# A change to a kernel

A Trainium2 kernel in Tile for eight cores. Each change is traced through the code before it is run; then its result is given, and at the end why.

## The inputs

From the reference program:

~~~python
kernel_name = 'mk_early_fusion_d1_tok_img1024_r4_38bcdd'
~~~

The reference program's inputs, by name, type and shape, before any split over the cores:

~~~text
x: bfloat16 [64, 3, 84, 84]
txt: bfloat16 [64, 77, 256]
L0_tok_W: bfloat16 [768, 256]
L0_attn_Wq: bfloat16 [256, 256]
L0_attn_Wk: bfloat16 [256, 256]
L0_attn_Wv: bfloat16 [256, 256]
L0_attn_gq: bfloat16 [16]
L0_attn_gk: bfloat16 [16]
L0_attn_Wo: bfloat16 [256, 256]
L0_attn_bo: bfloat16 [256]
L0_attn_ln_w: bfloat16 [256]
L0_attn_ln_b: bfloat16 [256]
L0_ffn_Wg: bfloat16 [256, 8]
L0_ffn_W1: bfloat16 [8, 256, 1024]
L0_ffn_b1: bfloat16 [8, 1024]
L0_ffn_W2: bfloat16 [8, 1024, 256]
L0_ffn_b2: bfloat16 [8, 256]
~~~

## The kernel

This version passes the check below. Parts that the changes do not touch are left out, as marked.

~~~python
import concourse.bass as bass
import concourse.tile as tile
from concourse import mybir
BF = mybir.dt.bfloat16
F16 = mybir.dt.float16
F32 = mybir.dt.float32
I32 = mybir.dt.int32
U32 = mybir.dt.uint32
ALU = mybir.AluOpType
ACT = mybir.ActivationFunctionType
AX = mybir.AxisListType
NB, T, NI, NT, D = 8, 102, 25, 77, 256
E, F, CAP = 8, 1024, 3264
GROUPS = [(0, 2), (2, 5), (5, 8)]
EPS = 1e-5
THRESH, SHARP = 0.29514, 15.0
SL = 128
Q = 4
def input_shard_spec():
    m = ("core_a", "core_b", "hbm")
    return {"x": (m, None, None, None), "txt": (m, None, None)}
def kernel(tc, ins, outs):
    nc = tc.nc
    V, S, G, PE, SP = nc.vector, nc.scalar, nc.gpsimd, nc.tensor, nc.sync
    x, txt, out = ins["x"], ins["txt"], outs[0]
    PSUM = bass.MemoryType.PSUM
    from contextlib import ExitStack
    es = ExitStack()
    with es:
        cp = es.enter_context(tc.tile_pool(name="const", bufs=1))
        wk = es.enter_context(tc.tile_pool(name="work", bufs=2))
        psp = es.enter_context(tc.tile_pool(name="psp", bufs=4, space=PSUM))
        BANKS = {"ps": 3, "av": 2, "yp": 2, "lg": 1}
        def ps(name, shape=(128, 512), dt=F32, tag="ps"):
            return psp.tile(list(shape), dt, name=name, tag=tag, bufs=BANKS[tag])
        def after(later, earlier):
            tc.add_manual_dep(later.ins, earlier.ins.name,
                              mybir.DependencyInfo(mybir.DependencyClass.NoSync, mybir.DependencyReason.DATA),
                              reason="accumulation groups share a bank")
        def spin(n):
            jp = ps("spin", tag="yp")
            for _ in range(n):
                PE.matmul(jp[:], lhsT=ident[:], rhs=wraw["Wq"][:].rearrange("p k d -> p (k d)"), start=True, stop=True)
        def behind(later, earlier, why):
            tc.add_manual_dep(later.ins, earlier.ins.name,
                              mybir.DependencyInfo(mybir.DependencyClass.Sync, mybir.DependencyReason.DATA), reason=why)
        ET = mybir.EngineType
# ... lines 48 to 50 left out
        pre_p = early.enter_context(tc.tile_pool(name="early", bufs=1))
        xs = pre_p.tile([96, 5, 4, 84], BF, name="xs")
# ... lines 53 to 55 left out
        Ht = pre_p.tile([NT, NB, D], BF, name="Ht")
        SP.dma_start(out=Ht[:], in_=txt[:, :, :].rearrange("b t d -> t b d"))
        wraw = {}
        for n in ("Wq", "Wk", "Wv", "Wo"):
            wraw[n] = cp.tile([128, 2, D], BF, name="r" + n)
        sv = cp.tile([128, 128], BF, name="sv")
# ... lines 62 to 65 left out
        ones = cp.tile([128, 128], BF, name="ones")
        G.memset(ones[:], 1.0)
        half = cp.tile([128, 8], F32, name="half")
        V.memset(half[:], -0.5)
        warm = cp.tile([1, 1], F32, name="warm")
        S.activation(warm[:], half[0:1, 0:1], ACT.Gelu)
        ident = cp.tile([128, 128], BF, name="ident")
# ... lines 73 to 76 left out
        tw = pre_p.tile([128, 6, D], BF, name="tw")
        G.dma_start(out=tw[:], in_=ins["L0_tok_W"][:, :].rearrange("(k p) d -> p k d", p=128))
        H = cp.tile([128, NB, D], F32, name="H")
        bo = cp.tile([128, D], BF, name="bo")
        wg = cp.tile([128, 2, E], BF, name="wg")
        b2T = cp.tile([128, E, 2], F32, name="b2T")
        W1 = cp.tile([128, E, 2, F], BF, name="W1")
        W2 = cp.tile([128, E, 8, D], BF, name="W2")
        b1r = cp.tile([128, E, 2, 128], BF, name="b1r")
        xp = pre_p.tile([96, 4, 400], BF, name="xp")
        scr = nc.dram_tensor("patch_scr", [600, 256], BF)
# ... lines 88 to 93 left out
        un = pre_p.tile([128, 5, 256], BF, name="un")
        und = SP.dma_start(out=un[:120, :, :], in_=scr[:, :].rearrange("(a p) i -> p a i", p=120))
        upper = cp.tile([128, 128], BF, name="upper")
        hsel = cp.tile([128, 8], BF, name="hsel")
        htmp = cp.tile([128, 8], BF, name="htmp")
# ... lines 99 to 102 left out
        hall = pre_p.tile([32, 4, 128], BF, name="hall")
        hall2 = pre_p.tile([32, 4, 128], BF, name="hall2")
# ... lines 105 to 109 left out
        pk = pre_p.tile([32, 2, 16], F32, name="pk")
        G.affine_select(out=pk[:], in_=ones[:32, :32].rearrange("p (j k) -> p j k", j=2), pattern=[[-1, 2], [-2, 16]],
                        compare_op=ALU.is_equal, fill=0.0, base=0, channel_multiplier=1)
        gv2 = cp.tile([2, 128], BF, name="gv2")
        G.dma_start(out=gv2[0:1, :], in_=ins["L0_attn_gq"][:].unsqueeze(0).unsqueeze(0).broadcast_to([1, 8, 16]))
        G.dma_start(out=gv2[1:2, :], in_=ins["L0_attn_gk"][:].unsqueeze(0).unsqueeze(0).broadcast_to([1, 8, 16]))
        cb = cp.tile([128, 1], F32, name="cb")
# ... lines 117 to 119 left out
        iof = cp.tile([128, 128], F32, name="iof")
        G.iota(iof[:], pattern=[[1, 128]], base=0, channel_multiplier=0, allow_small_or_imprecise_dtypes=True)
        ioe = cp.tile([128, E], F32, name="ioe")
        G.iota(ioe[:], pattern=[[SL, E]], base=0, channel_multiplier=0, allow_small_or_imprecise_dtypes=True)
        io16 = cp.tile([128, 128], F16, name="io16")
        G.tensor_scalar(io16[:], iof[:], -1000.0, 1.0, op0=ALU.add, op1=ALU.mult)
        onf = pre_p.tile([128, T], F32, name="onf")
        G.memset(onf[:], 1.0)
        shf = pre_p.tile([128, T], F32, name="shf")
        G.affine_select(out=shf[:], in_=onf[:], pattern=[[-1, T]], compare_op=ALU.is_equal, fill=0.0,
                        base=NI, channel_multiplier=1)
        shi = pre_p.tile([128, 4, NI], F32, name="shi")
        G.affine_select(out=shi[:], in_=onf[:, :NI].unsqueeze(1).broadcast_to([128, 4, NI]), pattern=[[-32, 4], [-1, NI]],
                        compare_op=ALU.is_equal, fill=0.0, base=0, channel_multiplier=1)
        trif = cp.tile([128, 8, 8], F32, name="trif")
        G.affine_select(out=trif[:], in_=onf[:, :64].rearrange("p (a b) -> p a b", a=8), pattern=[[1, 8], [-1, 8]],
                        compare_op=ALU.is_gt, fill=0.0, base=0, channel_multiplier=0)
        bsel = cp.tile([128, 4, SL], BF, name="bsel")
        G.affine_select(out=bsel[:], in_=ones[:].unsqueeze(1).broadcast_to([128, 4, SL]), pattern=[[-1, 4], [0, SL]],
                        compare_op=ALU.is_equal, fill=0.0, base=0, channel_multiplier=1)
        row0 = cp.tile([128, 128], BF, name="row0")
        G.affine_select(out=row0[:], in_=ones[:], pattern=[[0, 128]], compare_op=ALU.is_equal, fill=0.0,
                        base=0, channel_multiplier=1)
        RW = 3 * T + 128
        ress = [cp.tile([128, RW], F16, name=f"res{j}") for j in range(8)]
        for t_ in ress:
            G.memset(t_[:, 4 * T:], 0.0)
        GR = [{"gi": gi, "b0": b0, "nb": b1 - b0} for gi, (b0, b1) in enumerate(GROUPS)]
        acc = cp.tile([128, 24], BF, name="acc")
        V.memset(acc[:], 0.0)
        for gd in GR:
            gd["x2"] = cp.tile([128, gd["nb"], D], BF, name=f"x2_{gd['gi']}")
            G.memset(gd["x2"][96:128], 0.0)
            gd["pm"] = cp.tile([128, gd["nb"], 8], F32, name=f"pm_{gd['gi']}")
            G.memset(gd["pm"][96:128], 0.0)
            gd["n"] = cp.tile([1, 12], I32, name=f"n32_{gd['gi']}")
            for j, c_ in enumerate((1, SL, 4, 2)):
                G.memset(gd["n"][:, 8 + j:9 + j], c_)
        sc2 = cp.tile([128, NB, 2], F32, name="sc2")
# ... lines 159 to 170 left out
        def lnln(mv, rows, nb, tag, res, eng=V):
            ab = wk.tile([128, 2, nb], F32, name="ab", tag=tag + "ab")
# ... lines 173 to 177 left out
            y = wk.tile([128, 2 * nb], F32, name="rs_y", tag=tag + "y")
# ... lines 179 to 181 left out
            else:
                t = wk.tile([128, 2 * nb], F32, name="rs_t", tag=tag + "t")
                ti = wk.tile([128, 2 * nb], I32, name="rs_i", tag=tag + "i")
# ... lines 185 to 195 left out
            sc = wk.tile([128, nb], F32, name="sc", tag=tag + "sc")
# ... lines 197 to 201 left out
        def drain(*gens):
            gens = list(gens)
            while gens:
                for g in list(gens):
                    if next(g, "end") == "end":
                        gens.remove(g)
        x1T = cp.tile([128, 2, NB, T], BF, name="x1T")
        qp = cp.tile([128, 2, 2, NB, T], BF, name="qp")
        kk = cp.tile([128, 2, NB, T], BF, name="kk")
        def qkproj(cs, cols, nb, half, t0, w, rawt, sqt, sq):
            for c in cs:
                i, m = c // 2, c % 2
                pt = ps("qk")
                for k in range(2):
                    PE.matmul(pt[:, :cols], lhsT=wqk[:, k, i, 128 * m:128 * m + 128], rhs=x1T[:, k, half:half + nb, t0:t0 + w],
                              start=k == 0, stop=k == 1)
                S.activation(rawt[:, c, :], pt[:, :cols], ACT.Identity, bias=bqk[:, c:c + 1])
                sq.tensor_tensor(sqt[:, c, :], rawt[:, c, :], rawt[:, c, :], op=ALU.mult)
                yield
        def invnorm(ss, rows, n, tag, res):
            y = pre_p.tile([128, n], F32, name="in_y", tag=tag + "y")
            t = pre_p.tile([128, n], F32, name="in_t", tag=tag + "t")
            ti = pre_p.tile([128, n], I32, name="in_i", tag=tag + "i")
            rn = pre_p.tile([128, n], BF, name="rn", tag=tag + "rn")
# ... lines 226 to 238 left out
        stt_ = wk.tile([128, NB, 6], F32, name="stt_", tag="stt_")
        mvt = wk.tile([128, NB, 2], F32, name="mvt", tag="mvt")
        sct_ = cp.tile([128, NB], F32, name="sct_")
        rawt = [pre_p.tile([128, 4, Q * NT], BF, name=f"raw{q}") for q in range(2)]
        sqt = [pre_p.tile([128, 4, Q * NT], BF, name=f"sq{q}") for q in range(2)]
        x1p, rnt, lt = {}, [[], []], [[], []]
        def text_stats(q):
            for b in range(Q * q, Q * q + Q):
                V.bn_stats(stt_[:NT, b, :], Ht[:, b, :])
                yield
            for b in range(Q * q, Q * q + Q):
                V.bn_aggr(mvt[:NT, b, :], stt_[:NT, b, :])
                yield
        def text_ln(q, eng):
            return lnln(mvt[:, Q * q:Q * q + Q, :], NT, Q, f"lt{q}", lt[q], eng)
        def text_x1(q):
            V.tensor_copy(sct_[:NT, Q * q:Q * q + Q], lt[q][1][:NT, :])
            x1p[q] = ps("x1p", (128, 2, Q, 128), BF)
            for bb in range(Q):
                b = Q * q + bb
                x1 = wk.tile([128, D], BF, name="x1", tag="x1", bufs=4)
                V.tensor_scalar(x1[:NT], Ht[:, b, :], mvt[:NT, b, 0:1], lt[q][0][:NT, Q + bb:Q + bb + 1], op0=ALU.subtract, op1=ALU.mult)
                for m in range(2):
                    PE.transpose(x1p[q][:, m, bb, :NT], x1[:NT, 128 * m:128 * m + 128], ident[:NT, :NT])
        def text_x1T(q):
            for m in range(2):
                S.copy(x1T[:, m, Q * q:Q * q + Q, NI:T], x1p[q][:, m, :, :NT])
        def text_qk(q, cs, sq):
            return qkproj(cs, Q * NT, Q, Q * q, NI, NT, rawt[q], sqt[q], sq)
        def text_ss(q):
            sst = ps("sst", tag="lg")
            for bb in range(Q):
                for c in range(4):
                    o0 = 32 * bb + 8 * c
                    PE.matmul(sst[:NT, o0:o0 + 8], lhsT=sqt[q][:, c, NT * bb:NT * bb + NT], rhs=hsel[:], start=True, stop=True)
            return invnorm(sst[:NT, :128], NT, 128, f"it{q}", rnt[q])
        def text_rnT(q):
            tp = ps("rnp", (128, Q, 256), BF)[:32]
            for bb in range(Q):
                PE.transpose(tp[:, bb, :NT], rnt[q][0][:NT, 32 * bb:32 * bb + 32], ident[:NT, :NT])
            rnT = wk.tile([32, Q, NT], BF, name="rnT", tag="rnT")
            S.copy(rnT[:], tp[:, :, :NT])
            return rnT
        def text_norm(q, rnT, vs, pool=(4, 5)):
            for v in vs:
# ... lines 284 to 287 left out
                if v in pool:
                    rs_ = wk.tile([128, Q * NT], BF, name="rs_", tag="rs_", bufs=3)
# ... lines 290 to 294 left out
        def smalls():
            par = pre_p.tile([32, 2], F32, name="par")
            V.reduce_sum(par[:], pk[:], axis=AX.X)
            yield
            for v in range(6):
                if v < 4:
                    V.tensor_scalar(hrow[:, v, :], hall2[:, v // 2, :], par[:, v % 2:v % 2 + 1], None, op0=ALU.mult)
                else:
                    V.tensor_copy(hrow[:, v, :], hall2[:, v - 2, :])
                yield
        def gates():
            gps = ps("gps", (128, 1024), BF)
            PE.transpose(gps[:, :2], gv2[:, :], ident[:2, :2])
            gT = cp.tile([128, 2], F32, name="gT")
            V.tensor_copy(gT[:], gps[:, :2])
            yield
            for i in range(2):
                for m in range(2):
                    V.tensor_scalar(gsel[:, i, m, 16 * i + 8 * m:16 * i + 8 * m + 8], hsel[:], gT[:, i:i + 1], None, op0=ALU.mult)
                    yield
        hrow = cp.tile([32, 6, 128], BF, name="hrow")
        gsel = cp.tile([128, 2, 2, 32], BF, name="gsel")
        V.memset(gsel[:], 0.0)
        unT = pre_p.tile([128, 2, NB, 96], BF, name="unT")
# ... lines 319 to 321 left out
        vT = cp.tile([128, 4], F32, name="vT")
        S.copy(vT[:], vps[:, :4])
        lnb = cp.tile([128, 2], BF, name="lnb")
        S.copy(lnb[:], vps[:, 2:4])
        S.copy(b2T[:].rearrange("p e m -> p (e m)"), vps[:, 4:20])
        wqk = cp.tile([128, 2, 2, D], BF, name="wqk")
# ... lines 328 to 339 left out
        bqk = cp.tile([128, 4], F32, name="bqk")
# ... lines 341 to 354 left out
        for hf in range(2):
            tp = ups[hf]
            for a in range(5):
                PE.transpose(tp[:, 120 * a:120 * a + 120], un[:120, a, 128 * hf:128 * hf + 128], ident[:120, :120])
            (V.tensor_copy if hf == 0 else S.copy)(unT[:, hf, :, :75], tp[:, :600].rearrange("p (b u) -> p b u", b=NB))
        drain(qk0)
        spin(3)
        sti = wk.tile([128, 2, 6], F32, name="sti", tag="sti")
        mvi = wk.tile([128, 2, 2], F32, name="mvi", tag="mvi")
# ... lines 364 to 386 left out
        nmi = wk.tile([128, 1], F32, name="nmi", tag="nmi")
        V.scalar_tensor_tensor(nmi[:], mvi[:, 1, 0:1], -1.0, ri[:, 3:4], op0=ALU.mult, op1=ALU.mult)
        for q in range(2):
            x1 = wk.tile([128, D], BF, name="x1i", tag="x1i")
# ... lines 391 to 400 left out
        rawi = pre_p.tile([128, 4, NB * NI], BF, name="rawi")
        sqi = pre_p.tile([128, 4, NB * NI], BF, name="sqi")
        drain(qkproj(range(4), NB * NI, NB, 0, 0, NI, rawi, sqi, V))
        drain(lni)
        ssi = ps("ssi", tag="lg")
# ... lines 406 to 414 left out
        def H_img(bs):
            for b in bs:
                S.copy(H[0:NI, b, :], emb[b // Q][32 * (b % Q):32 * (b % Q) + NI, :D])
# ... lines 418 to 420 left out
        rnTi = wk.tile([32, 200], BF, name="rnTi", tag="rnTi")
# ... lines 422 to 424 left out
        for v in (0, 1, 4, 2, 3, 5):
            c = v // 2 if v < 4 else v - 2
            rb = ps("rbi")
            PE.matmul(rb[:, :NB * NI], lhsT=hrow[:, v, :], rhs=rnTi[:], start=True, stop=True)
            o = (qp[:, v // 2, v % 2, :, :] if v < 4 else kk[:, v - 4, :, :])[:, :, 0:NI]
            V.tensor_tensor(o, rb[:, :NB * NI].rearrange("p (b t) -> p b t", b=NB),
                            rawi[:, c, :].rearrange("p (b t) -> p b t", b=NB), op=ALU.mult)
        def v_scale(q):
            sps = ps("sps", tag="lg")
            PE.matmul(sps[:T, 0:Q], lhsT=shf[:NT, :], rhs=sct_[:NT, Q * q:Q * q + Q], start=True, stop=False, skip_group_check=True)
            for bb in range(Q):
                PE.matmul(sps[:NI, bb:bb + 1], lhsT=shi[:, bb, :], rhs=sci[:, q:q + 1],
                          start=False, stop=bb == Q - 1, skip_group_check=True)
            V.tensor_copy(sc2[:T, Q * q:Q * q + Q, 1], sps[:T, :Q])
# ... lines 439 to 456 left out
        cnt = cp.tile([128, 17], F32, name="cnt")
        V.memset(cnt[:], 0.0)
        top = cp.tile([1, 8], F32, name="top")
        V.memset(top[:], 0.0)
        mv2 = cp.tile([128, NB, 2], F32, name="mv2")
        def stage2(b):
            gt = wk.tile([128, 2, 16], F32, name="gt", tag="gt", bufs=3)
            gv = wk.tile([128, D], BF, name="gv", tag="gv", bufs=3)
# ... lines 465 to 496 left out
            coll = wk.tile([128, D], BF, name="coll", tag="coll")
# ... lines 498 to 503 left out
            cT = wk.tile([128, 2, T], BF, name="cT", tag="cT")
# ... lines 505 to 510 left out
            st2 = wk.tile([128, 6], F32, name="st2", tag="st2")
            V.bn_stats(st2[:T, :], H[:T, b, :])
            V.bn_aggr(mv2[:T, b, :], st2[:T, :])
        def onehot(gd, ep):
            for e in (2 * ep, 2 * ep + 1):
                for i in range(gd["nb"]):
                    V.tensor_scalar(gd["S"][:, i, e, :], io16[:, :SL], gd["pm"][:, i, e:e + 1], None, op0=ALU.is_equal)
        def stage3(gd):
            gi, b0, nb, x2, pm, n32 = (gd[n] for n in ("gi", "b0", "nb", "x2", "pm", "n"))
            a2 = wk.tile([128, nb], F32, name="a2", tag="a2")
            V.tensor_scalar(a2[:T], mv2[:T, b0:b0 + nb, 1], EPS, None, op0=ALU.add)
            r2 = wk.tile([128, nb], F32, name="r2", tag="r2")
            G.tensor_tensor(r2[:T], a2[:T], half[:T, :nb], op=ALU.pow)
            yield
            nm = wk.tile([128, nb], F32, name="nm", tag="nm")
            V.scalar_tensor_tensor(nm[:T], mv2[:T, b0:b0 + nb, 0], -1.0, r2[:T], op0=ALU.mult, op1=ALU.mult)
            lgp = ps("lgp", tag="lg")
            x2T = wk.tile([128, nb, 2, T], BF, name="x2T", tag="x2T", bufs=1)
# ... lines 529 to 548 left out
            lg = wk.tile([128, nb, 8], F32, name="lg", tag="lg")
            S.copy(lg[:T].rearrange("p b e -> p (b e)"), lgp[:T, :8 * nb])
            mx = wk.tile([128, nb, 8], F32, name="mx", tag="mx")
            ix = wk.tile([128, nb, 8], U32, name="ix", tag="ix")
# ... lines 553 to 556 left out
            mk = cp.tile([128, nb, 24], BF, name=f"mk_{gi}")
# ... lines 558 to 577 left out
            Sm = late.tile([128, nb, E, SL], BF, name="S_", tag="S_")
# ... lines 579 to 581 left out
            lp = cp.tile([128, nb, 24], F32, name=f"lp_{gi}")
# ... lines 583 to 587 left out
            if gi < len(GROUPS) - 1:
                row = wk.tile([128, nb, 8], F32, name="row", tag="row")
                V.tensor_tensor(row[:T], lp[:T, :, 16:24], ioe[:T].unsqueeze(1).broadcast_to([T, nb, 8]), op=ALU.add)
                idf = wk.tile([128, 2, nb], F32, name="idf", tag="idf")
                rw = wk.tile([128, nb, 8], F32, name="rw", tag="rw")
# ... lines 593 to 595 left out
                idx = cp.tile([128, 2, nb], U32, name=f"idx_{gi}")
                gd["idx"] = idx
                V.tensor_scalar(idx[:T], idf[:T], float(E * SL - 1), None, op0=ALU.min)
            d = wk.tile([128, nb, 8], F32, name="d", tag="d")
            V.tensor_tensor(d[:T], mx[:T, :, 0:1].broadcast_to([T, nb, 8]), lg[:T], op=ALU.subtract)
            th = wk.tile([128, nb, 8], F32, name="th", tag="th")
            S.activation(th[:T], d[:T], ACT.Tanh, scale=0.5)
            nu = wk.tile([128, nb, 8], F32, name="nu", tag="nu")
# ... lines 604 to 607 left out
            z = wk.tile([128, nb], F32, name="z", tag="z")
            V.reduce_sum(z[:T], nu[:T], axis=AX.X)
            V.tensor_tensor(nu[:T], nu[:T], mk[:T, :, 8:16], op=ALU.mult)
            w12 = cp.tile([128, 2, nb], F32, name=f"w12_{gi}")
# ... lines 612 to 617 left out
        def exchange():
            thr = cp.tile([128, 16], F32, name="thr")
# ... lines 620 to 624 left out
            call = cp.tile([128, 8, 17], F32, name="call")
# ... lines 626 to 630 left out
            pre = cp.tile([128, 8, 16], F32, name="pre")
            big = cp.tile([1, 2], F32, name="big")
            V.reduce_max(big[:, 0:1], call[0:1, :, 16], axis=AX.X)
            flag = cp.tile([1, 1], I32, name="flag")
# ... lines 635 to 638 left out
            off = cp.tile([128, 8], F32, name="off")
# ... lines 640 to 643 left out
        def experts(gd):
            gi, nb, x2, Sm = gd["gi"], gd["nb"], gd["x2"], gd["S"]
            gd["ydr"] = nc.dram_tensor(f"y_rows{gi}", [E * SL, D], BF)
# ... lines 647 to 671 left out
            def dispatch(ep):
# ... lines 673 to 684 left out
                xe = late.tile([128, 2, 2, SL], BF, name="xe", tag="xe")
                for e2 in range(2):
                    r = shp[ET.DVE, 2 * ep + e2]
                    V.tensor_copy(xe[:, e2, :, :].shape_from_register(r), dp[:, e2, :, :].shape_from_register(r))
                xes[ep] = xe
            def layer1(e):
                hT = hTs[state.setdefault("hn", 0) % 3]
                state["hn"] += 1
                hs[e] = hT
                for a in range(2):
                    hp = ps("hp", (128, 4, SL))
                    PE.matmul(hp[:].shape_from_register(shp["PE4", e]), lhsT=b1r[:, e, a, :],
                              rhs=bsel[:].shape_from_register(shp["PE4", e]), start=True, stop=False, skip_group_check=True)
                    for f in range(4):
                        for m in range(2):
                            PE.matmul(hp[:, f, :].shape_from_register(shp[ET.PE, e]),
                                      lhsT=W1[:, e, m, 128 * (4 * a + f):128 * (4 * a + f) + 128],
                                      rhs=xes[e // 2][:, e % 2, m, :].shape_from_register(shp[ET.PE, e]),
                                      start=False, stop=(f == 3 and m == 1), skip_group_check=True)
                    r = shp[ET.Activation, e]
                    S.activation(hT[:, 4 * a:4 * a + 4, :].shape_from_register(r), hp[:].shape_from_register(r), ACT.Gelu)
            def layer2(e):
                ep, e2 = e // 2, e % 2
                if e2 == 0:
                    ys[ep] = ps("yp", (128, 2, 2, SL), tag="yp")
                    yTs[ep] = yTt[state.setdefault("yn", 0) % 2]
                    state["yn"] += 1
                yp = ys[ep]
                for m in range(2):
                    for f in range(8):
                        mi = PE.matmul(yp[:, e2, m, :].shape_from_register(shp[ET.PE, e]), lhsT=W2[:, e, f, 128 * m:128 * m + 128],
                                       rhs=hs[e][:, f, :].shape_from_register(shp[ET.PE, e]), start=f == 0, stop=f == 7)
                        if f == 0 and "ylast" in state:
                            after(mi, state["ylast"])
                    state["ylast"] = mi
                r = shp["DVE1", e]
                for m in range(2):
                    V.tensor_scalar(yTs[ep][:, e2, m, :].shape_from_register(r), yp[:, e2, m, :].shape_from_register(r),
                                    b2T[:, e, m:m + 1], None, op0=ALU.add)
            def turn(ep):
                tp = ps("yt", (128, 2, 512), BF)
                for e2 in range(2):
                    for m in range(2):
                        PE.transpose(tp[:, e2, 128 * m:128 * m + 128], yTs[ep][:, e2, m, :], ident[:])
                y = late.tile([128, 2, D], BF, name="y", tag="y" if gi < len(GROUPS) - 1 else f"yl{ep}", bufs=2 if gi < len(GROUPS) - 1 else 1)
                if gi < len(GROUPS) - 1:
                    S.copy(y[:], tp[:, :, :D])
                    SP.dma_start(out=gd["ydr"][256 * ep:256 * ep + 256, :].rearrange("(e s) d -> s e d", e=2), in_=y[:])
                else:
                    for h in range(2):
                        S.activation(y[:, h, :], tp[:, h, :D], ACT.Copy, scale=gd["ws"][:, 2 * ep + h:2 * ep + h + 1])
                gd.setdefault("y", []).append(y)
            dispatch(0)
            for e in range(E + 2):
                if e % 2 == 0 and e // 2 + 1 < 4 and gi < len(GROUPS) - 1:
                    onehot(gd, e // 2 + 1)
                if e < E:
                    layer1(e)
                    if e % 2 == 0 and e // 2 + 1 < 4:
                        dispatch(e // 2 + 1)
                if e % 2 == 1 and e >= 3:
                    turn((e - 3) // 2)
                if 0 < e <= E:
                    layer2(e - 1)
                yield
        def weights(gd):
            gi, b0, nb = gd["gi"], gd["b0"], gd["nb"]
            mk, lp, w12, thr = gd["mk"], gd["lp"], gd["w12"], state["thr"]
            kf = cp.tile([128, nb, 16], F32, name=f"kf{gi}")
            gd["kf"] = kf
            V.tensor_tensor(kf[:T], lp[:T, :, 0:16], thr[:T].unsqueeze(1).broadcast_to([T, nb, 16]), op=ALU.is_lt)
            V.tensor_tensor(kf[:T], kf[:T], mk[:T, :, 0:16], op=ALU.mult)
            for kk_ in range(2):
                V.tensor_tensor(kf[:T, :, 8 * kk_:8 * kk_ + 8], kf[:T, :, 8 * kk_:8 * kk_ + 8],
                                w12[:T, kk_, :].unsqueeze(2).broadcast_to([T, nb, 8]), op=ALU.mult)
            wt = cp.tile([128, nb, 2], F32, name=f"wt{gi}")
            gd["wt"] = wt
            V.reduce_sum(wt[:T], kf[:T].rearrange("p b (k e) -> p b k e", k=2), axis=AX.X)
            if gi == len(GROUPS) - 1:
                wf = cp.tile([128, nb, 8], BF, name="wf")
                V.tensor_tensor(wf[:T], kf[:T, :, 0:8], kf[:T, :, 8:16], op=ALU.add)
                wsp = ps("wsp", tag="lg")
                last = None
                for e in range(E):
                    for i in range(nb):
                        mi = PE.matmul(wsp[:, e:e + 1], lhsT=gd["S"][:T, i, e, :], rhs=wf[:T, i, e:e + 1], start=i == 0, stop=i == nb - 1)
                        if i == 0 and last is not None:
                            after(mi, last)
                        last = mi
                ws = cp.tile([128, E], F32, name="ws")
                V.tensor_copy(ws[:], wsp[:, :E])
                gd["ws"] = ws
        def store(gd, fins, pool=None):
            b0, nb = gd["b0"], gd["nb"]
            ev = [(pool or evp).tile([128, 8, D], BF, name="ev", tag=f"ev{i}") for i in range(nb)]
            with tc.collective(replica_groups=[list(range(8))], shared_outs=[t_[:T] for t_ in ev], sems=nb) as cc:
                for i in range(nb):
                    cc.remote_dma_broadcast_einops(ev[i][:T], fins[i], remote_sem=cc.sems[i], repeat="R p f -> S p R f")
                for i in range(nb):
                    cc.wait_inc(cc.sems[i], 16, acquire=[ev[i][:T]])
            ov = out[:, :, :].rearrange("(r b) t d -> t r b d", r=8)
            for i in range(nb):
                SP.dma_start(out=ov[0:96, :, b0 + i, :], in_=ev[i][0:96])
                (S if gd["gi"] == len(GROUPS) - 1 else G).dma_start(out=ov[96:T, :, b0 + i, :], in_=ev[i][96:T])
        def combine(gd):
            gi, b0, nb = gd["gi"], gd["b0"], gd["nb"]
            wt, idx = gd["wt"], gd["idx"]
            fins = []
            for i in range(nb):
                fin = late.tile([128, D], BF, name="fin", tag=f"fin{i}")
                hy = late.tile([128, D], F32, name="hy", tag="hy")
                for kk_ in range(2):
                    yk = late.tile([128, D], BF, name="yk", tag=f"yk{kk_}", bufs=3)
                    G.indirect_dma_start(out=yk[:T, :], out_offset=None, in_=gd["ydr"][:, :],
                                         in_offset=bass.IndirectOffsetOnAxis(ap=idx[:T, kk_, i:i + 1], axis=0))
                    V.scalar_tensor_tensor(hy[:T] if kk_ == 0 else fin[:T, :], yk[:T, :], wt[:T, i, kk_:kk_ + 1],
                                           H[:T, b0 + i, :] if kk_ == 0 else hy[:T], op0=ALU.mult, op1=ALU.add)
                fins.append(fin[:T, :])
            store(gd, fins)
        def slots_T(gd):
            gd["ST"] = []
            for i in range(gd["nb"]):
                sp = ps("swp", (128, E, 128), BF)
                for e in range(E):
                    PE.transpose(sp[:, e, :T], gd["S"][:T, i, e, :], ident[:T, :T])
                ST = late.tile([128, E, T], BF, name="ST", tag=f"ST{i}", bufs=1)
                (V.tensor_copy if i % 2 == 0 else S.copy)(ST[:], sp[:, :, :T])
                gd["ST"].append(ST)
        def combine_last(gd):
            ops = [ps("op", tag="av" if i < 2 else "lg") for i in range(gd["nb"])]
            for e in range(E):
                for i in range(gd["nb"]):
                    PE.matmul(ops[i][:T, :D], lhsT=gd["ST"][i][:, e, :], rhs=gd["y"][e // 2][:, e % 2, :], start=e == 0, stop=e == E - 1)
                    if i == gd["nb"] - 1 and e < E - 1:
                        yield
            fins = []
            for i in range(gd["nb"]):
                fin = late.tile([128, D], BF, name="fin", tag=f"fin{i}")
                V.tensor_tensor(fin[:T, :], ops[i][:T, :D], H[:T, gd["b0"] + i, :], op=ALU.add)
                fins.append(fin[:T, :])
            store(gd, fins)
        def dense(dp_):
            for gd in GR:
                nb, b0 = gd["nb"], gd["b0"]
                n = nb * T
                wd = dp_.tile([128, 3, E], F32, name="wd", tag="wd")
                V.tensor_tensor(wd[:T, :nb], gd["kf"][:T, :, 0:8], gd["kf"][:T, :, 8:16], op=ALU.add)
                tp = ps("xdp", (128, nb, 2, 128), BF)
                for i in range(nb):
                    for m in range(2):
                        PE.transpose(tp[:, i, m, :T], gd["x2"][:T, i, 128 * m:128 * m + 128], ident[:T, :T])
                xd = dp_.tile([128, 2, 3, T], BF, name="xd", tag="xd")
                V.tensor_copy(xd[:, :, :nb, :].rearrange("p m b t -> p b m t"), tp[:, :, :, :T])
                ac = dp_.tile([128, 3, D], F32, name="ac", tag="ac")
                V.tensor_copy(ac[:T, :nb], H[:T, b0:b0 + nb, :])
                b2 = dp_.tile([1, E, D], BF, name="b2", tag="b2")
                SP.dma_start(out=b2[:], in_=ins["L0_ffn_b2"][:, :].unsqueeze(0))
                for e in range(E):
                    hd = dp_.tile([128, 8, 3 * T], BF, name="hd", tag="hd")
                    for f in range(8):
                        hp = ps("hd_")
                        PE.matmul(hp[:, :n], lhsT=b1r[:, e, f // 4, :], rhs=bsel[:, f % 4, 0:1].broadcast_to([128, n]), start=True, stop=False)
                        for m in range(2):
                            PE.matmul(hp[:, :n], lhsT=W1[:, e, m, 128 * f:128 * f + 128],
                                      rhs=xd[:, m, :nb, :].rearrange("p b t -> p (b t)"), start=False, stop=m == 1)
                        S.activation(hd[:, f, :n], hp[:, :n], ACT.Gelu)
                    for i in range(nb):
                        yp = ps("yd", tag="av")
                        PE.matmul(yp[:T, :D], lhsT=row0[0:1, :T], rhs=b2[:, e, :], start=True, stop=False)
                        for f in range(8):
                            PE.matmul(yp[:T, :D], lhsT=hd[:, f, T * i:T * i + T], rhs=W2[:, e, f, :], start=False, stop=f == 7)
                        V.scalar_tensor_tensor(ac[:T, i, :], yp[:T, :D], wd[:T, i, e:e + 1], ac[:T, i, :], op0=ALU.mult, op1=ALU.add)
                fins = []
                for i in range(nb):
                    fin = dp_.tile([128, D], BF, name="find", tag=f"fin{i}")
                    V.tensor_copy(fin[:T], ac[:T, i, :])
                    fins.append(fin[:T, :])
                store(gd, fins, dp_)
        def step(g, n=1):
            for _ in range(n):
                if next(g, "end") == "end":
                    return False
            return True
        att = [stage2(b) for b in range(NB)]
        rt_ = [stage3(gd) for gd in GR]
        ex = [experts(gd) for gd in GR]
        plan = {0: ("t", "t"), 1: ("", "t"), 2: ("t", "t"), 3: ("t r0", "r0"), 4: ("r0", "r0"), 5: ("r0", "x0 r0"),
                6: ("x0 r1", "x0 r1"), 7: ("x0 r1", "x0 r1"), 8: ("x0 r1", "x0 r1"), 9: ("x0 r2", "x0 r2")}
        def fill(r, part):
            if r < 6:
                spin(2 if part == 0 else 2)
            for w in plan.get(r, ("", ""))[part].split():
                step(t1 if w == "t" else (rt_ if w[0] == "r" else ex)[int(w[1])])
        t1 = text1()
        for r in range(-1, NB + 2):
            if 0 <= r < NB:
                step(att[r])
            if 0 <= r - 2 < NB:
                step(att[r - 2])
            if 0 <= r - 1 < NB:
                step(att[r - 1])
            fill(r, 0)
            if 0 <= r + 1 < NB:
                step(att[r + 1])
            if 0 <= r < NB:
                step(att[r])
            if 0 <= r - 1 < NB:
                step(att[r - 1])
            if r == 3:
                early.close()
                fast = es.enter_context(ExitStack())
                late = fast.enter_context(tc.tile_pool(name="late", bufs=2, reuse_waits="tile"))
                evp = fast.enter_context(tc.tile_pool(name="evp", bufs=1, reuse_waits="tile"))
                hTs = [late.tile([128, 8, SL], BF, name=f"hT{j}", bufs=1) for j in range(3)]
                yTt = [late.tile([128, 2, 2, SL], BF, name=f"yT{j}", bufs=1) for j in range(2)]
                for t_ in hTs + yTt:
                    G.memset(t_[:], 0.0)
            fill(r, 1)
        step(ex[0])
        step(ex[1])
        step(rt_[2])
        step(ex[1], 2)
        step(rt_[2])
        step(ex[1], 2)
        step(rt_[2])
        order.__exit__(None, None, None)
        step(ex[1])
        exchange()
        step(rt_[2])
        step(ex[1])
        weights(GR[0])
        combine(GR[0])
        slots_T(GR[2])
        step(ex[1], 9)
        step(ex[2], 2)
        weights(GR[2])
        weights(GR[1])
        step(ex[2])
        combine(GR[1])
        last_ = combine_last(GR[2])
        for e in range(3, E + 2):
            step(ex[2])
            if e % 2 == 1:
                step(last_, 2)
        step(last_, 9)
        fast.close()
        flag = nc.values_load(state["flag"][0:1, 0:1], min_val=0, max_val=1, skip_runtime_bounds_check_because="a comparison")
        with tc.If(flag > 0):
            with tc.tile_pool(name="dense", bufs=2) as dp_:
                dense(dp_)
~~~

## The check

Each version is built for the chip and then run in the instruction-level simulator with its race detector on. The run must end, and the outputs must be finite and agree with the reference within bounds. A version can fail by a data race, a semaphore race, a deadlock, NaN or inf, wrong values, a read of memory that it has not written, or a refusal by the build. The simulator fills memory that was never written with NaN and refuses most reads of bytes that still belong to an earlier tile. Tile gives a tile its slot at its first write; tiles of one tag take their slots in the order in which the code first writes them, while other ready work may be reordered; a deadlock over slots is found when the kernel is built. The race detector takes semaphore waits and drains, with what follows from them, as order. Queue order serves between TensorE's matmuls and transposes, except in the row-tile case below; on another engine it does not order a compute instruction's write after an earlier compute instruction's read, whatever the distance. It also counts as data races, when nothing orders them, two engines on one PSUM bank and 32-partition quadrant, reads included; two matmuls from different row tiles of one tiling mode into one bank and quadrant; and two Pool instructions in which different Q7 cores both read or both write the same 16 partitions, the cores being counted from each operand's start partition. A wait on an engine's compute instruction covers its earlier compute instructions. Most reads of SBUF or PSUM bytes last written under another tensor's name are refused, padding included.

## Change 1, to the kernel above

~~~diff
--- before.py
+++ after.py
@@ -883,13 +883,13 @@
                 step(att[r - 2])
             if 0 <= r - 1 < NB:
                 step(att[r - 1])
+            if 0 <= r - 2 < NB:
+                step(att[r - 2])
             fill(r, 0)
             if 0 <= r + 1 < NB:
                 step(att[r + 1])
             if 0 <= r < NB:
                 step(att[r])
-            if 0 <= r - 1 < NB:
-                step(att[r - 1])
             if r == 3:
                 early.close()
                 fast = es.enter_context(ExitStack())
~~~

### Trace

1. The diff has two hunks, both in the `for r in range(-1, NB + 2)` loop.
   - Hunk 1 adds a second guarded `step(att[r - 2])` just before `fill(r, 0)`.
   - Hunk 2 removes the guarded `step(att[r - 1])` that stood before `if r == 3`.
   - Touched indirectly: the emission position of parts 5 and 6 of each `stage2(b)`, with their work tags (`coll`, `cT`, `st2`) and any PSUM tags they use. No shape, address, semaphore or operand is altered.

2. Does each generator still get every part? Before, block b was advanced at r=b-1 (part 1), r=b (2, 3), r=b+1 (4, 5) and r=b+2 (6). After, it is r=b-1 (1), r=b (2, 3), r=b+1 (4) and r=b+2 (5, 6). That is six in both. First trip, r=-1: only `step(att[r + 1])` runs, part 1 of block 0. Middle trip, r=4: part 2 of block 4, part 5 of 2, part 4 of 3, part 6 of 2, fill, part 1 of 5, part 3 of 4. Last trip, r=9: parts 5 and 6 of block 7, where r-2=7 passes the guard. No part is lost, whatever the hidden number of yields.

3. Is `mv2` read before it is written? The tail is `V.bn_aggr(mv2[:T, b, :], st2[:T, :])`; the reader is `V.tensor_scalar(a2[:T], mv2[:T, b0:b0 + nb, 1], ...)` in `stage3`. Group 0 needs blocks 0 and 1; block 1 ends at r=3 before `fill(3, 0)`, whose plan is `"t r0"`. Group 1 needs block 4, which ends at r=6 before the first `r1`. Group 2 needs block 7, which ends at r=9 before `"x0 r2"`. In each case the sixth call stands above `fill(r, 0)`, which is why the added call sits there. `H`, read later by `combine`, closes with it.

4. Could part 5 now reach a tile of a closed pool? `early.close()` runs at r=3. Part 5 of block 2 moves from before it to r=4, after it. In the unchanged version part 5 of block 3 already ran at r=4, and blocks 2 and 3 lie in the same half (`b // Q` is 0 for both). If a pre_p read in that part failed the check, it would already have failed it for block 3, unless a hidden line depends on b more finely. Visible tiles of `stage2` come from `wk`, `cp` and PSUM.

5. Do the three-deep work tags still suffice? `gt` and `gv` have `bufs=3`. Their writing part is not printed. Taking part 1 as the earliest: block b is written at r=b-1, b+1 at r=b, b+2 at r=b+1, b+3 at r=b+2 after parts 5 and 6 of b. At most three are live even if the last read is in part 6.

6. Two-deep tags: `coll`, `cT`, `st2`. If `coll` is written in part 4 and read in part 5, block b's part 5 at r=b+2 comes before part 4 of b+1 in the same trip. From part 5 to part 6 only part 4 of the next block intervenes, so `cT` overlaps at most two blocks there. A tile first written in part 3 and last read in part 5 has blocks b and b+1 live, and b+2 comes after part 5 of b: two slots again.

7. Could PSUM slots deadlock? `BANKS` gives ps 3, av 2, yp 2, lg 1. A tile held from part 4 to part 5 now also spans `fill(r, 1)` and part 2 of the next block. A delayed release alone is no deadlock; a cycle needs the releasing work to wait, directly or through other work or an engine's fixed order, for the write that needs the slot. Something written in part 2 with a two-slot tag and held to part 5 would have three blocks open when part 2 of b+2 precedes part 5 of b. The tags inside `stage2` are left out, so this stays possible but unshown. Parts 5 to 6 were already held across `fill(r, 1)` and part 2 before, and part 4 across `fill(r, 0)`.

8. Races: no instruction is added or removed, only reordered across blocks. Tile derives waits from the new code order, and two live PSUM tiles never share a bank. Blocks write different `H` and `mv2` columns. Manual `after` edges printed lie in `experts` and `weights`, untouched.

9. Weighing: nothing printed fails. The riskiest shift is part 5 moved past `fill(r, 1)` and the next part 2, with PSUM slots as the possible trouble; the `mv2` ordering closes because part 6 still precedes `fill(r, 0)`. The forecast is a pass, with a slot deadlock as the main alternative.

Verdict before the run: it passes the check (chance of passing: 71 in 100).

### Result

The version passed the check.

## Why change 1 passed

A near version read memory that it had not written, or went out of bounds:

~~~text
concourse.bass_interp.WorkerFailure: Worker process crashed during simulation: 1 (exit code 1), 2 (exit code 1), 3 (exit code 1), 4 (exit code 1), 5 (exit code 1), 6 (exit code 1), 7 (exit code 1), 8 (exit code 1)
Worker 1 raised RuntimeError: Attempt to read data for sbuf tensor mv2_669 (id: 124) accessed memory that's partially uninitialized
(The other workers' errors are in this exception's `raised`, and on stderr.)
~~~

From that version to this one:

~~~diff
--- before.py
+++ after.py
@@ -884,9 +884,9 @@
             if 0 <= r - 1 < NB:
                 step(att[r - 1])
+            if 0 <= r - 2 < NB:
+                step(att[r - 2])
             fill(r, 0)
             if 0 <= r + 1 < NB:
                 step(att[r + 1])
-            if 0 <= r - 2 < NB:
-                step(att[r - 2])
             if 0 <= r < NB:
                 step(att[r])
~~~

The risk is `mv2`. `stage2(b)` ends with `V.bn_aggr(mv2[:T, b, :], st2[:T, :])`, and the first step of `stage3` reads `mv2[:T, b0:b0 + nb, 1]` for the whole group. That read is issued inside `fill(r, 0)`: `r0` at r=3, `r1` at r=6, `r2` at r=9. The last blocks of the groups are 1, 4 and 7, so at those trips each takes its fifth and sixth step as `step(att[r - 2])`. Here both stand above `fill(r, 0)`, so the writer is traced before the reader and Tile can order the pair.

The near version has the second `step(att[r - 2])` below `fill(r, 0)` and `step(att[r + 1])`. Block 1 has then taken only five steps when `r0` starts, and its column of `mv2` is unwritten. The message names `mv2_669` as partially uninitialized, likely at that group 0 read. The same order would recur for blocks 4 and 7 (not run).

The deciding rule comes from the code and the message: a read traced ahead of its only writer finds unwritten bytes, since Tile then places the write after the read.

On a chip. No chip run of this version is shown, and a pass in the simulator leaves that open.

The trace in hindsight. The forecast was right. Step 3 decided it; its trips and blocks recount correctly.

False words:
- Step 1, "two hunks": the diff has one hunk, which adds one guarded step and removes another.
- Step 2, "only `step(att[r + 1])` runs": at r=-1 each `fill` also runs `spin(2)`.
- Step 4, "`wk`, `cp` and PSUM": no PSUM tile is printed in `stage2`.
- Step 7, "part 2 of the next block": it is part 2 of b+2. The wait from part 4 to part 5 now also spans part 6 of b-1.
- Step 8, "only reordered across blocks": part 5 also moves past `fill(r, 1)` and, for block 2, past `early.close()`.

Steps 4 to 7 rested on left-out `stage2` lines. The pass settles for this build the doubts about slot deadlock and closed-pool reads.

To carry over. When a step of a hand-interleaved generator moves, count how many steps each block has taken at the first consumer's trip, and check that the step writing the shared tile still stands above that consumer in code order.
